# A change to a kernel

A Trainium2 kernel in Tile. Each change is traced through the code before it is run; then its result is given, and at the end why.

## The inputs

From the reference program:

~~~python
kernel_name = 'mk_adj_preln_d2_adj_64_8a1050'
~~~

The reference program's inputs, by name, type and shape:

~~~text
x: float32 [4096, 64]
adj: float32 [4096, 4096]
L0_gnn_weight: float32 [64, 64]
L0_gnn_bias: float32 [64]
L1_gnn_weight: float32 [64, 64]
L1_gnn_bias: float32 [64]
~~~

## The kernel

This version passes the check below. Parts that the changes do not touch are left out, as marked.

~~~python
import math
from contextlib import ExitStack
import numpy as np
import concourse.bass as bass
import concourse.tile as tile
from concourse import mybir
from concourse.masks import make_identity, make_lower_triangular
from concourse._compat import with_exitstack
F32 = mybir.dt.float32
BF16 = mybir.dt.bfloat16
F8 = mybir.dt.float8e4
AF = mybir.ActivationFunctionType
ALU = mybir.AluOpType
AX = mybir.AxisListType
PSUM = bass.MemoryType.PSUM
P = 128
LN_EPS = 1e-5
MIN_NORM = 1e-15
DEG_MIN = 1e-8
MAX_NEIGH = 100.0
CLIP2 = 2.0 * math.atanh(float(np.float32(1.0 - 1e-5)))
HALF_CLIP2 = float(np.float32(CLIP2 / 2.0))
CLIP2 = 2.0 * HALF_CLIP2
U_MIN = 2e-4
U_SLOPE = 2.0 * (2.0 / 3.0 - 8.0 / 15.0 * U_MIN)
Y_MIN = 2.0 ** -24
B_MIN = 1e-7
LN_SHIFT = 34
# ... lines 29 to 36 stand in the diff
    adj: bass.AP,
    w0: bass.AP,
    b0: bass.AP,
    w1: bass.AP,
    b1: bass.AP,
    out: bass.AP,
):
    nc = tc.nc
    N, D = x.shape
    NB = N // P
    SB = 4
    SW = SB * P
    NS = NB // SB
    DA = D + 2
    x_v = x.rearrange("(b p) c -> p b c", p=P)
    out_v = out.rearrange("(b p) c -> p b c", p=P)
    const = ctx.enter_context(tc.tile_pool(name="const", bufs=1))
    maskp = ctx.enter_context(tc.tile_pool(name="mask", bufs=1))
    vp = ctx.enter_context(tc.tile_pool(name="vp", bufs=1, space=bass.MemoryType.DRAM))
    nc.scalar.preload_act_table_set("natural_log_exp_and_others")
    ident = const.tile([P, P], F32, name="ident")
    make_identity(nc, ident)
    ones = const.tile([P, P], F32, name="ones")
    nc.vector.memset(ones, 1.0)
    shp_c = const.tile([P, 1], F32, name="shp_c")
    nc.vector.memset(shp_c, 0.5 * LN_SHIFT * LN2)
    shm_c = const.tile([P, 1], F32, name="shm_c")
    nc.vector.memset(shm_c, -0.5 * LN_SHIFT * LN2)
    low_c = const.tile([P, 1], F32, name="low_c")
    nc.vector.memset(low_c, U_SLOPE * U_MIN)
    one_deg = const.tile([P, D + 3], BF16, name="one_deg")
    nc.vector.memset(one_deg, 0.0)
    nc.vector.memset(one_deg[:, D + 2 : D + 3], 1.0)
    ident_b = const.tile([P, P], BF16, name="ident_b")
    nc.vector.tensor_copy(ident_b, ident)
    w0_sb = const.tile([D, D], F32, name="w0_sb")
    nc.scalar.dma_start(out=w0_sb, in_=w0)
    w1_sb = const.tile([D, D], F32, name="w1_sb")
    nc.scalar.dma_start(out=w1_sb, in_=w1)
    b0_sb = const.tile([P, D], F32, name="b0_sb")
    nc.scalar.dma_start(out=b0_sb, in_=b0.partition_broadcast(P))
    b1_sb = const.tile([P, D], F32, name="b1_sb")
    nc.scalar.dma_start(out=b1_sb, in_=b1.partition_broadcast(P))
    def cols(t, n=D):
        return t.unsqueeze(2).to_broadcast([t.shape[0], t.shape[1], n])
    def layernorm_relu(pool, xin, h, sq):
        mean = pool.tile([P, NB], F32, name="ln_mean")
        ve = pool.tile([P, NB], F32, name="ln_ve")
        r = pool.tile([P, NB], F32, name="ln_r")
        t = pool.tile([P, NB], F32, name="ln_t")
        nc.vector.tensor_reduce(mean, xin, AX.X, ALU.add)
        nc.vector.tensor_scalar(mean, mean, 1.0 / D, None, ALU.mult)
        nc.vector.tensor_tensor(h, xin, cols(mean), ALU.subtract)
        nc.scalar.activation(sq, h, AF.Square)
        nc.vector.tensor_reduce(ve, sq, AX.X, ALU.add)
        nc.vector.tensor_scalar(ve, ve, 1.0 / D, LN_EPS, ALU.mult, ALU.add)
        nc.scalar.activation(r, ve, AF.Ln)
        nc.scalar.activation(r, r, AF.Exp, scale=-0.5)
        nc.vector.tensor_tensor(t, r, r, ALU.mult)
        nc.vector.tensor_tensor(t, t, ve, ALU.mult)
        nc.vector.tensor_scalar(t, t, -0.5, 1.5, ALU.mult, ALU.add)
        nc.vector.tensor_tensor(r, r, t, ALU.mult)
        nc.vector.scalar_tensor_tensor(h, h, 0.0, cols(r), ALU.max, ALU.mult)
    masks = [maskp.tile([P, NB, SW], F8, name=f"mask{s}") for s in range(NS)]
    v_dram = vp.tile([N, D], F32, name="v_dram")
    with ExitStack() as l0:
        keep = l0.enter_context(tc.tile_pool(name="keep", bufs=1))
        hb = keep.tile([P, NB, DA + 1], F32, name="hb")
        lhs = keep.tile([DA, N], F32, name="lhs")
        bv = keep.tile([P, NB], F32, name="bv")
        ab = keep.tile([P, NB], F32, name="ab")
        rb = keep.tile([P, NB], F32, name="rb")
        sg = keep.tile([P, NB], F32, name="sg")
        nsg = keep.tile([P, NB], F32, name="nsg")
        kap = keep.tile([P, NB], F32, name="kap")
        with tc.tile_pool(name="prep", bufs=1) as prep, tc.tile_pool(
            name="prep_ps", bufs=2, space=PSUM
        ) as pps:
            xin = prep.tile([P, NB, D], F32, name="xin")
            nc.sync.dma_start(out=xin, in_=x_v)
            h = prep.tile([P, NB, D], F32, name="h")
            sq = prep.tile([P, NB, D], F32, name="sq")
            x2 = prep.tile([P, NB], F32, name="x2")
            layernorm_relu(prep, xin, h, sq)
            nc.scalar.activation(sq, h, AF.Square)
            nc.vector.tensor_reduce(x2, sq, AX.X, ALU.add)
            nc.vector.tensor_scalar(bv, x2, -1.0, 1.0, ALU.mult, ALU.add)
            nc.vector.tensor_scalar(ab, bv, -1.0, None, ALU.mult)
# ... lines 125 to 135 left out
            for g in range(NS):
                tp = pps.tile([P, SW], F32, name="tp")
# ... lines 138 to 140 left out
        adjp = l0.enter_context(tc.tile_pool(name="adjp", bufs=4))
# ... lines 142 to 145 left out
        fin = l0.enter_context(tc.tile_pool(name="fin", bufs=1))
        ps_u = l0.enter_context(tc.tile_pool(name="ps_u", bufs=2, space=PSUM))
        ps_a = l0.enter_context(tc.tile_pool(name="ps_a", bufs=2, space=PSUM))
        ps_g = l0.enter_context(tc.tile_pool(name="ps_g", bufs=2, space=PSUM))
        ps_m = l0.enter_context(tc.tile_pool(name="ps_m", bufs=2, space=PSUM))
# ... lines 151 to 156 left out
            tp = ps_m.tile([P, SW], F32, name="mi")
# ... lines 158 to 161 left out
            sp = ps_m.tile([P, SW], F32, name="mi")
# ... lines 163 to 174 left out
        def load(s, j):
            a_sb = adjp.tile([P, SB, P], F32, name="a_sb")
            nc.sync.dma_start(
                out=a_sb,
                in_=adj[bass.ts(s, SW), bass.ts(j, P)].rearrange("(b p) f -> p b f", p=P),
            )
            return a_sb
# ... lines 182 to 211 left out
        def transpose(t):
            a_ps = ps_a.tile([P, SW], BF16, name="a_ps")
            upper = t["a"].bitcast(BF16)
            for k in range(SB):
                nc.tensor.transpose(a_ps[:, bass.ts(k, P)], upper[:, k, 1 : 2 * P : 2], ident_b)
            nc.scalar.activation(masks[t["s"]][:, t["j"], :], a_ps, AF.Copy, saturate=False)
# ... lines 218 to 226 left out
            gs = fin.tile([DA + 1, SW], F32, name="gs")
            nc.scalar.copy(gs, gr["g"][0 : DA + 1, :])
            gp = ps_m.tile([P, SW], F32, name="mi")
# ... lines 230 to 234 left out
            kd = fin.tile([P, SB], F32, name="kd")
# ... lines 236 to 256 left out
            tp = ps_m.tile([P, SW], F32, name="mi")
            for k in range(SB):
                nc.tensor.transpose(tp[0:D, bass.ts(k, P)], tmp[:, k, :], ident)
            at = fin.tile([DA + 1, SW], F32, name="gs")
            nc.scalar.copy(at[0:D, :], tp[0:D, :])
            tr = ps_m.tile([P, SW], F32, name="mi")
# ... lines 263 to 277 left out
        tiles = [(s, j) for s in range(NS) for j in range(NB)]
        live = {}
# ... lines 280 to 302 left out
    l1 = ctx.enter_context(tc.tile_pool(name="l1", bufs=1))
    x1 = l1.tile([P, NB, D], F32, name="x1")
    sup = l1.tile([P, NB, 2 * D], BF16, name="sup")
    sup3 = l1.tile([P, NB, D], BF16, name="sup3")
    tri_f = l1.tile([P, P], F32, name="tri_f")
    make_lower_triangular(nc, tri_f, val=1.0, diag=False)
    nc.vector.scalar_tensor_tensor(tri_f, ident, -BIG, tri_f, ALU.mult, ALU.add)
    before = l1.tile([P, P], BF16, name="before")
    nc.vector.tensor_copy(before, tri_f)
    rest = l1.tile([P, P], BF16, name="rest")
    nc.vector.tensor_scalar(rest, tri_f, -1.0, 1.0, ALU.mult, ALU.add)
    w_c = l1.tile([P, 1], F32, name="w_c")
# ... lines 315 to 318 left out
    nc.gpsimd.iota(rows, pattern=[[P, NB]], base=0, channel_multiplier=1)
    with tc.tile_pool(name="mid", bufs=1) as mid, tc.tile_pool(name="mid2", bufs=2) as mid2, tc.tile_pool(
        name="mid_ps", bufs=2, space=PSUM
    ) as mps:
        nc.sync.dma_start(out=x1, in_=x_v)
        h = mid.tile([P, NB, D], F32, name="h1")
        sq = mid.tile([P, NB, D], F32, name="sq1")
        vn = mid.tile([P, NB], F32, name="vn")
        th = mid.tile([P, NB], F32, name="th")
        v_all = mid.tile([P, NB, D], F32, name="v_all")
        for b in range(NB):
            nc.gpsimd.indirect_dma_start(
                out=v_all[:, b, :],
                out_offset=None,
                in_=v_dram,
                in_offset=bass.IndirectOffsetOnAxis(ap=rows[:, b : b + 1], axis=0),
# ... lines 335 to 342 left out
        nc.vector.tensor_tensor(sq, v_all, cols(th), ALU.mult)
        nc.vector.tensor_tensor(x1, x1, sq, ALU.add)
        layernorm_relu(mid, x1, h, sq)
        for g in range(NS):
            bs = bass.ts(g, SB)
            tp = mps.tile([P, SW], F32, name="tp1")
            for k in range(SB):
                nc.tensor.transpose(tp[0:D, bass.ts(k, P)], h[:, g * SB + k, :], ident)
            ht = mid2.tile([D, SW], F32, name="ht")
            nc.scalar.copy(ht, tp[0:D, :])
            sp = mps.tile([P, SB, D], F32, name="sp1")
            for k in range(SB):
                nc.tensor.matmul(
                    sp[:, k, :], lhsT=ht[:, bass.ts(k, P)], rhs=w1_sb, start=True, stop=True
                )
            res = mid2.tile([P, SB, D], F32, name="res")
            nc.vector.tensor_copy(res, sp)
            parts = [sup[:, bs, 0:D], sup[:, bs, D : 2 * D], sup3[:, bs, :]]
            for n, part in enumerate(parts):
                nc.vector.tensor_copy(part, res)
                if n < 2:
                    nc.vector.tensor_tensor(res, res, part, ALU.subtract)
        nc.vector.tensor_tensor(x1, x1, b1_sb.unsqueeze(1).to_broadcast([P, NB, D]), ALU.add)
    wk = ctx.enter_context(tc.tile_pool(name="wk", bufs=8))
    fk = ctx.enter_context(tc.tile_pool(name="fk", bufs=2))
    def write(s, o_ps, pool):
        bs = bass.ts(s, SB)
        ot = fk.tile([P, SW], F32, name="ot")
        nc.scalar.mul(ot, o_ps, 2.0**W_SHIFT)
        rp = pool.tile([P, SW], F32, name=f"t{s % 4}")
        rpv = rp[:, 0 : SB * D].rearrange("p (k c) -> p k c", k=SB)
        for k in range(SB):
            nc.tensor.matmul(
                rpv[:, k, :], lhsT=ot[:, bass.ts(k, P)], rhs=pair, start=True, stop=True
            )
        o_sb = fk.tile([P, SB, D], F32, name="o_sb")
        nc.vector.tensor_tensor(o_sb, rpv, x1[:, bs, :], ALU.add)
        nc.sync.dma_start(out=out_v[:, bs, :], in_=o_sb)
    for half in range(2):
        with tc.tile_pool(name=f"ps_t{half}", bufs=1, space=PSUM) as ps_t, tc.tile_pool(
            name=f"ps_o{half}", bufs=1, space=PSUM
        ) as ps_o:
            groups = range(half * 4, half * 4 + 4)
            t_ps = {s: ps_t.tile([P, SW], F32, name=f"t{s % 4}") for s in groups}
            o_ps = {s: ps_o.tile([P, SW], F32, name=f"o{s % 4}") for s in groups}
            def gather(j, ws):
                for s, w in ws.items():
                    nc.tensor.matmul(
                        o_ps[s], lhsT=sup[:, j, :], rhs=w, start=(j == NB - 1), stop=(j == 0)
                    )
                for s, w in ws.items():
                    nc.tensor.matmul(
                        o_ps[s][0:D, :],
                        lhsT=sup3[:, j, :],
                        rhs=w,
                        start=False,
                        stop=(j == 0),
                        skip_group_check=True,
                    )
            with tc.manual_schedule():
                prev = None
                for j in reversed(range(NB)):
                    for s in groups:
                        nc.tensor.matmul(
                            t_ps[s],
                            lhsT=before,
                            rhs=masks[s][:, j, :],
                            start=(j == NB - 1),
                            stop=True,
                            skip_group_check=True,
                        )
                    if prev is not None:
                        gather(*prev)
                    ws = {}
                    for s in groups:
                        ws[s] = wk.tile([P, SW], BF16, name="w")
                        nc.scalar.activation(ws[s], t_ps[s], AF.Exp, bias=w_c, scale=-LN2)
                    if j:
                        for s in groups:
                            nc.tensor.matmul(
                                t_ps[s],
                                lhsT=rest,
                                rhs=masks[s][:, j, :],
                                start=False,
                                stop=False,
                                skip_group_check=True,
                            )
                    prev = (j, ws)
# ... lines 431 to 436 stand in the diff
    from concourse.bass_utils import run_bass_kernel_spmd as _run
    nc = _bacc.Bacc("TRN2", target_bir_lowering=False, num_devices=1)
    arrays, args = {}, []
    for name in _INS:
        a = np.ascontiguousarray(inputs[name])
        arrays[f"in_{name}"] = a
        args.append(
            nc.dram_tensor(f"in_{name}", a.shape, mybir.dt.from_np(a.dtype), kind="ExternalInput").ap()
        )
    args.append(nc.dram_tensor("out_0", (4096, 64), F32, kind="ExternalOutput").ap())
    with tile.TileContext(nc) as tc:
        kernel_body(tc, *args)
    r = _run(nc, [arrays], core_ids=[0])
    return r.results[0]["out_0"]
~~~

## The check

Each version is built for the chip and then run in the instruction-level simulator with its race detector on. The run must end, and the outputs must be finite and agree with the reference within bounds. A version can fail by a data race, a semaphore race, a deadlock, NaN or inf, wrong values, a read of memory that it has not written, or a refusal by the build. The simulator fills memory that was never written with NaN and refuses most reads of bytes that still belong to an earlier tile. Tile gives a tile its slot at its first write; tiles of one tag take their slots in the order in which the code first writes them, while other ready work may be reordered; a deadlock over slots is found when the kernel is built.

## Change 1, to the kernel above

~~~diff
--- before.py
+++ after.py
@@ -29,8 +29,23 @@
 LN2 = math.log(2.0)
 BIG = 128.0
 W_SHIFT = 26
+I32 = mybir.dt.int32
+F8W = mybir.dt.float8e5
+QB = 8
+GRP = 16
+CAND = 24
+ELL = 8
+EXTRA = 8
+TAILW = CAND - ELL + EXTRA
+SUB = 32
+REST = 64
+TB = 2
+MAXT = 3
+ROW1 = 4096.0
+W8_SHIFT = 15
+MAX_DEG = 30
 @with_exitstack
-def kernel_body(
+def dense_path(
     ctx: ExitStack,
     tc: tile.TileContext,
     x: bass.AP,
@@ -431,6 +446,688 @@
                 gather(*prev)
             for s in groups:
                 write(s, o_ps[s], ps_t)
+@with_exitstack
+def kernel_body(
+    ctx: ExitStack,
+    tc: tile.TileContext,
+    x: bass.AP,
+    adj: bass.AP,
+    w0: bass.AP,
+    b0: bass.AP,
+    w1: bass.AP,
+    b1: bass.AP,
+    out: bass.AP,
+):
+    nc = tc.nc
+    N, D = x.shape
+    NB = N // P
+    NQ = NB // QB
+    QR = QB * P
+    DT = D + 1
+    UC = 512
+    NU = N // UC
+    NG = N // GRP
+    GB = P // GRP
+    NSL = 2 * ELL + MAXT * TB
+    SB = 4
+    SW = SB * P
+    x_v = x.rearrange("(b p) c -> p b c", p=P)
+    out_v = out.rearrange("(b p) c -> p b c", p=P)
+    dram = ctx.enter_context(tc.tile_pool(name="dram", bufs=1, space=bass.MemoryType.DRAM))
+    tab_d = dram.tile([N, DT], F32, name="tab_d")
+    hp_d = dram.tile([N, 3 * DT], BF16, name="hp_d")
+    tl_d = [dram.tile([QB, P, TAILW], F32, name=f"tl_d{q}") for q in range(NQ)]
+    ta_d = [dram.tile([P, SUB], F32, name=f"ta_d{q}") for q in range(NQ)]
+    flag_d = dram.tile([1, 1], I32, name="flag_d")
+    def by_rows(t):
+        return t.rearrange("(b p) c -> p b c", p=P)
+    with ExitStack() as fast:
+        const = fast.enter_context(tc.tile_pool(name="const", bufs=1))
+        maskp = fast.enter_context(tc.tile_pool(name="mask", bufs=1))
+        nc.scalar.preload_act_table_set("natural_log_exp_and_others")
+        ident = const.tile([P, P], F32, name="ident")
+        make_identity(nc, ident)
+        ident_b = const.tile([P, P], BF16, name="ident_b")
+        nc.vector.tensor_copy(ident_b, ident)
+        shp_c = const.tile([P, 1], F32, name="shp_c")
+        nc.vector.memset(shp_c, 0.5 * LN_SHIFT * LN2)
+        shm_c = const.tile([P, 1], F32, name="shm_c")
+        nc.vector.memset(shm_c, -0.5 * LN_SHIFT * LN2)
+        w_c = const.tile([P, 1], F32, name="w_c")
+        nc.vector.memset(w_c, (W8_SHIFT - BIG) * LN2)
+        b0_sb = const.tile([P, D], F32, name="b0_sb")
+        nc.scalar.dma_start(out=b0_sb, in_=b0.partition_broadcast(P))
+        b1_sb = const.tile([P, D], F32, name="b1_sb")
+        nc.scalar.dma_start(out=b1_sb, in_=b1.partition_broadcast(P))
+        w0_sb = const.tile([D, D], F32, name="w0_sb")
+        nc.scalar.dma_start(out=w0_sb, in_=w0)
+        w1_sb = const.tile([D, D], F32, name="w1_sb")
+        nc.scalar.dma_start(out=w1_sb, in_=w1)
+        before = const.tile([P, P], BF16, name="before")
+        rest = const.tile([P, P], BF16, name="rest_b")
+        part_i = const.tile([P, 1], I32, name="part_i")
+        nc.gpsimd.iota(part_i, pattern=[[0, 1]], base=0, channel_multiplier=1)
+        grp_i = const.tile([P, 1], I32, name="grp_i")
+        nc.vector.tensor_scalar(grp_i, part_i, 4, None, ALU.logical_shift_right)
+        grp = const.tile([P, 1], F32, name="grp")
+        nc.vector.tensor_copy(grp, grp_i)
+        col8_i = const.tile([P, GB], I32, name="col8_i")
+        nc.gpsimd.iota(col8_i, pattern=[[1, GB]], base=0, channel_multiplier=0)
+        gm = const.tile([P, GB], F32, name="gm")
+        nc.vector.tensor_scalar(gm, col8_i, grp, None, ALU.is_equal)
+        pw_i = const.tile([P, 1], I32, name="pw_i")
+        nc.vector.tensor_scalar(pw_i, part_i, GRP - 1, None, ALU.bitwise_and)
+        nc.vector.tensor_scalar(pw_i, pw_i, 135, None, ALU.add)
+        nc.vector.tensor_scalar(pw_i, pw_i, 23, None, ALU.logical_shift_left)
+        pk = const.tile([P, GB], BF16, name="pk")
+        nc.vector.tensor_scalar(pk, gm, pw_i.bitcast(F32), None, ALU.mult)
+        gn = const.tile([1, 2 * NG], BF16, name="gn")
+        ones_r = const.tile([1, P], BF16, name="ones_r")
+        nc.vector.memset(ones_r, 1.0)
+        ones_c = const.tile([P, 1], F32, name="ones_c")
+        nc.vector.memset(ones_c, 1.0)
+        row_b = const.tile([P, 1], F32, name="row_b")
+        nc.vector.tensor_copy(row_b, part_i)
+        nc.vector.tensor_scalar(row_b, row_b, ROW1, ROW1 - 1.0, ALU.mult, ALU.add)
+        row128 = const.tile([P, P], F32, name="row128")
+        full = const.tile([P, NQ, 6], F32, name="full")
+        nc.vector.memset(full, 0.0)
+        bv = const.tile([P, NB], F32, name="bv")
+        kap = const.tile([P, NB], F32, name="kap")
+        srb = const.tile([P, NB], F32, name="srb")
+        deg = const.tile([P, NB], F32, name="deg")
+        ell_v = const.tile([P, NB, ELL], F32, name="ell_v")
+        ell_i = const.tile([P, NB, ELL], I32, name="ell_i")
+        tail_i = const.tile([P, NB, TB], I32, name="tail_i")
+        tail_r = const.tile([P, NB, TB], F32, name="tail_r")
+        acc = const.tile([P, NB, D], F32, name="acc")
+        nc.vector.memset(acc, 0.0)
+        def cols(t, n=D):
+            return t.unsqueeze(2).to_broadcast([t.shape[0], t.shape[1], n])
+        def layernorm_relu(pool, xin, h, sq):
+            nb = xin.shape[1]
+            mean = pool.tile([P, nb], F32, name="ln_mean")
+            ve = pool.tile([P, nb], F32, name="ln_ve")
+            r = pool.tile([P, nb], F32, name="ln_r")
+            t = pool.tile([P, nb], F32, name="ln_t")
+            nc.vector.tensor_reduce(mean, xin, AX.X, ALU.add)
+            nc.vector.tensor_scalar(mean, mean, 1.0 / D, None, ALU.mult)
+            nc.vector.tensor_tensor(h, xin, cols(mean), ALU.subtract)
+            nc.scalar.activation(sq, h, AF.Square)
+            nc.vector.tensor_reduce(ve, sq, AX.X, ALU.add)
+            nc.vector.tensor_scalar(ve, ve, 1.0 / D, LN_EPS, ALU.mult, ALU.add)
+            nc.scalar.activation(r, ve, AF.Ln)
+            nc.scalar.activation(r, r, AF.Exp, scale=-0.5)
+            nc.vector.tensor_tensor(t, r, r, ALU.mult)
+            nc.vector.tensor_tensor(t, t, ve, ALU.mult)
+            nc.vector.tensor_scalar(t, t, -0.5, 1.5, ALU.mult, ALU.add)
+            nc.vector.tensor_tensor(r, r, t, ALU.mult)
+            nc.vector.scalar_tensor_tensor(h, h, 0.0, cols(r), ALU.max, ALU.mult)
+        masks = [maskp.tile([P, NB + 1, QR], F8, name=f"mask{q}") for q in range(NQ)]
+        with tc.tile_pool(name="prep", bufs=1) as prep:
+            gn_i = prep.tile([1, 2 * NG], I32, name="gn_i")
+            nc.gpsimd.iota(gn_i, pattern=[[0, 2], [1, NG]], base=0, channel_multiplier=0)
+            nc.vector.tensor_copy(gn, gn_i)
+            row_i = prep.tile([P, P], I32, name="row_i")
+            nc.gpsimd.iota(row_i, pattern=[[1, P]], base=1, channel_multiplier=0)
+            nc.vector.tensor_copy(row128, row_i)
+            tri_f = prep.tile([P, P], F32, name="tri_f")
+            make_lower_triangular(nc, tri_f, val=1.0, diag=False)
+            nc.vector.scalar_tensor_tensor(tri_f, ident, -BIG, tri_f, ALU.mult, ALU.add)
+            nc.vector.tensor_copy(before, tri_f)
+            nc.vector.tensor_scalar(rest, tri_f, -1.0, 1.0, ALU.mult, ALU.add)
+            xin = prep.tile([P, NB, D], F32, name="xin")
+            nc.sync.dma_start(out=xin, in_=x_v)
+            tab = prep.tile([P, NB, DT], F32, name="tab")
+            sq = prep.tile([P, NB, D], F32, name="sq")
+            x2 = prep.tile([P, NB], F32, name="x2")
+            ab = prep.tile([P, NB], F32, name="ab")
+            sg = prep.tile([P, NB], F32, name="sg")
+            h = tab[:, :, 1:DT]
+            layernorm_relu(prep, xin, h, sq)
+            nc.scalar.activation(sq, h, AF.Square)
+            nc.vector.tensor_reduce(x2, sq, AX.X, ALU.add)
+            nc.vector.tensor_scalar(bv, x2, -1.0, 1.0, ALU.mult, ALU.add)
+            nc.vector.tensor_scalar(ab, bv, -1.0, None, ALU.mult)
+            nc.vector.scalar_tensor_tensor(ab, bv, B_MIN, ab, ALU.max, ALU.max)
+            nc.vector.reciprocal(ab, ab)
+            nc.vector.tensor_scalar(kap, bv, MIN_NORM, 0.5, ALU.max, ALU.mult)
+            nc.vector.tensor_tensor(kap, kap, ab, ALU.mult)
+            nc.vector.tensor_scalar(sg, bv, 0.0, 2.0, ALU.is_ge, ALU.mult)
+            nc.vector.scalar_tensor_tensor(srb, sg, -1.0, ab, ALU.add, ALU.mult)
+            nc.vector.tensor_copy(tab[:, :, 0], srb)
+            nc.sync.dma_start(out=by_rows(tab_d), in_=tab)
+            hp = prep.tile([P, NB, 3, DT], BF16, name="hp")
+            for n in range(3):
+                nc.vector.tensor_copy(hp[:, :, n, :], tab)
+                if n < 2:
+                    nc.vector.tensor_tensor(tab, tab, hp[:, :, n, :], ALU.subtract)
+            nc.sync.dma_start(out=by_rows(hp_d), in_=hp.rearrange("p b n c -> p b (n c)"))
+        adjp = fast.enter_context(tc.tile_pool(name="adjp", bufs=4))
+        gp = fast.enter_context(tc.tile_pool(name="gp", bufs=2))
+        blk = fast.enter_context(tc.tile_pool(name="blk", bufs=1))
+        blk2 = fast.enter_context(tc.tile_pool(name="blk2", bufs=2))
+        lst = fast.enter_context(tc.tile_pool(name="lst", bufs=1))
+        mid = fast.enter_context(tc.tile_pool(name="mid", bufs=1))
+        ps_a = fast.enter_context(tc.tile_pool(name="ps_a", bufs=2, space=PSUM))
+        ps_w = fast.enter_context(tc.tile_pool(name="ps_w", bufs=1, space=PSUM))
+        ps_t = fast.enter_context(tc.tile_pool(name="ps_t", bufs=1, space=PSUM))
+        ps_o = fast.enter_context(tc.tile_pool(name="ps_o", bufs=1, space=PSUM))
+        ps_s = fast.enter_context(tc.tile_pool(name="ps_s", bufs=1, space=PSUM))
+        ps_m = fast.enter_context(tc.tile_pool(name="ps_m", bufs=1, space=PSUM))
+        st = {}
+        def load(rb, n):
+            a_ps = ps_a.tile([P, 2, SB, P], BF16, name="a_ps")
+            for m in range(2):
+                a_sb = adjp.tile([P, UC], F32, name="a_sb")
+                c = 2 * n + m
+                nc.sync.dma_start(out=a_sb, in_=adj[bass.ts(rb, P), bass.ts(c, UC)])
+                upper = a_sb.bitcast(BF16)[:, 1 : 2 * UC : 2]
+                for k in range(SB):
+                    nc.tensor.transpose(a_ps[:, m, k, :], upper[:, bass.ts(k, P)], ident_b)
+            q, b = divmod(rb, QB)
+            nc.scalar.activation(
+                masks[q][:, 2 * SB * n : 2 * SB * n + 2 * SB, bass.ts(b, P)],
+                a_ps.rearrange("p m k f -> p (m k) f"),
+                AF.Copy,
+                saturate=False,
+            )
+        def pack(rb, n):
+            q, b = divmod(rb, QB)
+            if n == 0 and rb % 2 == 0:
+                st["words"] = ps_w.tile([P, 2, NG], F32, name="words")
+                nc.tensor.matmul(
+                    st["words"].rearrange("p k g -> p (k g)"), lhsT=ones_r, rhs=gn,
+                    start=True, stop=False,
+                )
+            words = st["words"]
+            for j in range(2 * SB * n, 2 * SB * n + 2 * SB):
+                nc.tensor.matmul(
+                    words[:, rb % 2, bass.ts(j, GB)],
+                    lhsT=masks[q][:, j, bass.ts(b, P)],
+                    rhs=pk,
+                    start=False,
+                    stop=True,
+                    skip_group_check=True,
+                )
+        def fetch_words(rb):
+            st["wsb"] = lst.tile([P, 2, NG], F32, name="wsb")
+            nc.scalar.copy(st["wsb"], st["words"])
+        def search(rb):
+            q, b = divmod(rb, QB)
+            if b == 0:
+                st["cand", q] = lst.tile([P, QB, CAND], F32, name="cand")
+            src = st["wsb"][:, rb % 2, :]
+            for r in range(CAND // 8):
+                top = st["cand", q][:, b, r * 8 : r * 8 + 8]
+                nc.vector.max(out=top, in_=src)
+                if r < CAND // 8 - 1:
+                    nc.vector.match_replace(
+                        out=src, in_to_replace=top, in_values=src, imm_value=0.0
+                    )
+        def ell_lists(rb):
+            q, b = divmod(rb, QB)
+            w = st["cand", q][:, b : b + 2, 0:ELL]
+            r2 = slice(rb, rb + 2)
+            ci = lst.tile([P, 2, ELL], I32, name="ci2")
+            e = lst.tile([P, 2, ELL], I32, name="e2")
+            kk = lst.tile([P, 2, ELL], F32, name="kk2")
+            t = lst.tile([P, 2, ELL], F32, name="t2")
+            nc.vector.tensor_copy(ci, w)
+            nc.vector.tensor_scalar(
+                ci, ci, NG - 1, 4, ALU.bitwise_and, ALU.logical_shift_left
+            )
+            nc.vector.tensor_scalar(e, w.bitcast(I32), 23, None, ALU.logical_shift_right)
+            nc.vector.tensor_scalar(kk, e, -134.0, None, ALU.add)
+            nc.vector.tensor_tensor(t, kk, ci, ALU.add)
+            nc.vector.scalar_tensor_tensor(ell_v[:, r2], kk, 0.0, t, ALU.is_gt, ALU.mult)
+            nc.vector.tensor_scalar(ell_i[:, r2], ell_v[:, r2], -1.0, 0.0, ALU.add, ALU.max)
+        def tail_split(q):
+            cand = st["cand", q]
+            fl = full[:, q, :]
+            bs = bass.ts(q, QB)
+            nc.vector.tensor_reduce(fl[:, 0:1], cand[:, :, CAND - 1], AX.X, ALU.max)
+            nc.vector.tensor_scalar(fl[:, 0:1], fl[:, 0:1], 1.0 / NG, None, ALU.mult)
+            NC = QB * CAND
+            scr = mid.tile([P, 6 * NC], F32, name="scr")
+            gf, e, p = (scr[:, n * NC : (n + 1) * NC].bitcast(I32) for n in range(3))
+            v3 = scr[:, 3 * NC :].rearrange("p (a n b) -> p a n b", a=QB, n=3)
+            w = cand.rearrange("p a b -> p (a b)")
+            nc.vector.tensor_copy(gf, w)
+            nc.vector.tensor_scalar(
+                gf, gf, NG - 1, 4, ALU.bitwise_and, ALU.logical_shift_left
+            )
+            kk = e.bitcast(F32)
+            t = p.bitcast(F32)
+            for n in range(3):
+                wi = w.bitcast(I32)
+                nc.vector.tensor_scalar(p, wi, 0x7F800000, None, ALU.bitwise_and)
+                nc.vector.tensor_scalar(e, wi, 23, None, ALU.logical_shift_right)
+                nc.vector.tensor_tensor(w, w, p.bitcast(F32), ALU.subtract)
+                nc.vector.tensor_scalar(kk, e, -134.0, None, ALU.add)
+                nc.vector.tensor_tensor(t, kk, gf, ALU.add)
+                nc.vector.scalar_tensor_tensor(
+                    v3[:, :, n, :],
+                    kk.rearrange("p (a b) -> p a b", a=QB),
+                    0.0,
+                    t.rearrange("p (a b) -> p a b", a=QB),
+                    ALU.is_gt,
+                    ALU.mult,
+                )
+            nc.vector.tensor_reduce(fl[:, 1:2], w, AX.X, ALU.max)
+            nc.vector.tensor_scalar(fl[:, 1:2], fl[:, 1:2], 1.0 / NG, None, ALU.mult)
+            ex = lst.tile([P, QB, EXTRA], F32, name="ex")
+            for b in range(QB):
+                nc.vector.max(
+                    out=ex[:, b, :], in_=v3[:, b, 1:3, :].rearrange("p a b -> p (a b)")
+                )
+            nc.vector.tensor_reduce(fl[:, 2:3], ex[:, :, EXTRA - 1], AX.X, ALU.max)
+            tl = lst.tile([P, QB, TAILW], F32, name="tl")
+            NL = CAND - ELL
+            first = v3[:, :, 0, ELL:CAND]
+            for dst, v in ((tl[:, :, 0:NL], first), (tl[:, :, NL:TAILW], ex)):
+                nc.vector.tensor_scalar(dst, v, row_b, None, ALU.add)
+                nc.vector.scalar_tensor_tensor(dst, v, 0.0, dst, ALU.is_gt, ALU.mult)
+            nc.sync.dma_start(out=tl_d[q].rearrange("b p e -> p b e"), in_=tl)
+            vf = v3.rearrange("p a n b -> p a (n b)")
+            nc.vector.tensor_scalar(vf, vf, 0.0, None, ALU.is_gt)
+            nc.vector.tensor_reduce(deg[:, bs], vf, AX.X, ALU.add)
+            nc.vector.tensor_reduce(fl[:, 3:4], deg[:, bs], AX.X, ALU.max)
+            nc.vector.tensor_scalar(fl[:, 3:4], fl[:, 3:4], 1.0 / MAX_DEG, None, ALU.mult)
+        def tail_first(q):
+            ti = lst.tile([P, 8 * TAILW], F32, name="ti")
+            nc.sync.dma_start(
+                out=ti, in_=tl_d[q].rearrange("b (g r) e -> (b g) (r e)", r=8)
+            )
+            ta = lst.tile([P, SUB], F32, name="ta")
+            for r in range(SUB // 8):
+                top = ta[:, r * 8 : r * 8 + 8]
+                nc.vector.max(out=top, in_=ti)
+                if r < SUB // 8 - 1:
+                    nc.vector.match_replace(
+                        out=ti, in_to_replace=top, in_values=ti, imm_value=0.0
+                    )
+            nc.vector.tensor_copy(full[:, q, 4:5], ta[:, SUB - 1 : SUB])
+            tac = lst.tile([P, 4, SUB // 4], F32, name="tac")
+            nc.vector.tensor_copy(tac, ta.rearrange("p (m k) -> p k m", k=4))
+            nc.sync.dma_start(out=ta_d[q], in_=tac.rearrange("p k m -> p (k m)"))
+        def tail_second(q):
+            M = SUB // 4
+            GW = P // 8
+            tb_i = lst.tile([4 * QB, GW * M], F32, name="tb_i")
+            src = ta_d[q].rearrange("(b g) (k m) -> k b g m", g=GW, k=4)
+            for k in range(4):
+                nc.sync.dma_start(
+                    out=tb_i[k * QB : (k + 1) * QB, :].rearrange("b (g m) -> b g m", g=GW),
+                    in_=src[k],
+                )
+            tb = lst.tile([4 * QB, REST], F32, name="tb")
+            for r in range(REST // 8):
+                top = tb[:, r * 8 : r * 8 + 8]
+                nc.vector.max(out=top, in_=tb_i)
+                if r < REST // 8 - 1:
+                    nc.vector.match_replace(
+                        out=tb_i, in_to_replace=top, in_values=tb_i, imm_value=0.0
+                    )
+            nc.vector.tensor_copy(full[0 : 4 * QB, q, 5:6], tb[:, REST - 1 : REST])
+            lt = ps_m.tile([REST, 4 * QB], F32, name="mi")
+            nc.tensor.transpose(lt, tb, ident[0 : 4 * QB, 0 : 4 * QB])
+            li = lst.tile([P, QB, TB], I32, name="li")
+            for n in range(2):
+                nc.vector.tensor_copy(
+                    li[n * 64 : n * 64 + 64],
+                    lt.rearrange("p (t n b) -> p n b t", t=TB, n=2)[:, n],
+                )
+            bs = bass.ts(q, QB)
+            nc.vector.tensor_scalar(tail_i[:, bs], li, N - 1, None, ALU.bitwise_and)
+            nc.vector.tensor_scalar(li, li, 12, None, ALU.logical_shift_right)
+            nc.vector.tensor_copy(tail_r[:, bs], li)
+        def fetch(u):
+            rb = u["ell"]
+            u["hi"] = hi = blk.tile([P, 2, D], F32, name="hi")
+            nc.sync.dma_start(out=hi, in_=by_rows(tab_d)[:, rb : rb + 2, 1:DT])
+            if u["tail"]:
+                t0, nt = u["tail"]
+                u["hr"] = hr = blk.tile([P, MAXT, 3 * DT], BF16, name="hr")
+                nc.sync.dma_start(out=hr[:, 0:nt, :], in_=by_rows(hp_d)[:, t0 : t0 + nt, :])
+        def gather(u):
+            rb = u["ell"]
+            g = u["g"] = gp.tile([P, NSL, DT], F32, name="g")
+            idx = [ell_i[:, rb + b, s : s + 1] for b in range(2) for s in range(ELL)]
+            if u["tail"]:
+                t0, nt = u["tail"]
+                idx += [tail_i[:, t0 + b, t : t + 1] for b in range(nt) for t in range(TB)]
+            for k, i in enumerate(idx):
+                nc.gpsimd.indirect_dma_start(
+                    out=g[:, k, :],
+                    out_offset=None,
+                    in_=tab_d,
+                    in_offset=bass.IndirectOffsetOnAxis(ap=i, axis=0),
+                )
+            u["ns"] = len(idx)
+        def tail_rows(u):
+            if not u["tail"]:
+                return
+            t0, nt = u["tail"]
+            nb = nt * TB
+            oh = u["oh"] = blk.tile([P, MAXT * TB, P], BF16, name="oh")
+            row = tail_r[:, t0 : t0 + nt].rearrange("p b t -> p (b t)")
+            nc.vector.tensor_tensor(
+                oh[:, 0:nb],
+                row128.unsqueeze(1).to_broadcast([P, nb, P]),
+                cols(row, P),
+                ALU.is_equal,
+            )
+            mp = ps_m.tile([P, MAXT * TB, P], BF16, name="mi")
+            for k in range(nb):
+                nc.tensor.transpose(mp[:, k, :], oh[:, k, :], ident_b)
+            mt = blk.tile([P, MAXT * TB, P], BF16, name="mt")
+            nc.scalar.copy(mt[:, 0:nb], mp[:, 0:nb])
+            sel = u["sel"] = ps_s.tile([P, MAXT * TB, DT], F32, name="sel")
+            for k in range(nb):
+                for n in range(3):
+                    nc.tensor.matmul(
+                        sel[:, k, :],
+                        lhsT=mt[:, k, :],
+                        rhs=u["hr"][:, k // TB, n * DT : n * DT + DT],
+                        start=(n == 0),
+                        stop=(n == 2),
+                    )
+        E2 = 2 * ELL
+        def differ(u):
+            g, rb, ns = u["g"], u["ell"], u["ns"]
+            d = u["d"] = blk.tile([P, NSL, DT], F32, name="d")
+            nc.vector.tensor_tensor(
+                d[:, 0:E2, 0:D].rearrange("p (b s) c -> p b s c", b=2),
+                g[:, 0:E2, 1:DT].rearrange("p (b s) c -> p b s c", b=2),
+                u["hi"].unsqueeze(2).to_broadcast([P, 2, ELL, D]),
+                ALU.subtract,
+            )
+            w = u["w"] = blk.tile([P, NSL], F32, name="w")
+            nc.vector.tensor_tensor(
+                w[:, 0:E2].rearrange("p (b s) -> p b s", b=2),
+                g[:, 0:E2, 0].rearrange("p (b s) -> p b s", b=2),
+                srb[:, rb : rb + 2].unsqueeze(2).to_broadcast([P, 2, ELL]),
+                ALU.mult,
+            )
+            if ns > E2:
+                sel = u["sel"][:, 0 : ns - E2]
+                nc.vector.tensor_tensor(
+                    d[:, E2:ns, 0:D], g[:, E2:ns, 1:DT], sel[:, :, 1:DT], ALU.subtract
+                )
+                nc.vector.tensor_tensor(w[:, E2:ns], g[:, E2:ns, 0], sel[:, :, 0], ALU.mult)
+            rj = u["rj"] = blk.tile([P, NSL], F32, name="rj")
+            gj = g[:, 0:ns, 0]
+            nc.vector.scalar_tensor_tensor(rj[:, 0:ns], gj, -1.0, gj, ALU.mult, ALU.max)
+            nc.scalar.activation(g[:, 0:ns, 1:DT], d[:, 0:ns, 0:D], AF.Square)
+        def weigh(u, stage):
+            d, ns = u["d"], u["ns"]
+            if stage == 0:
+                for n in ("u", "q_", "r", "dd", "s2"):
+                    u[n] = blk.tile([P, NSL], F32, name=n)
+            w, rj, uu, qq, r, dd, s2 = (
+                u[n][:, 0:ns] for n in ("w", "rj", "u", "q_", "r", "dd", "s2")
+            )
+            if stage == 0:
+                d2 = d[:, 0:ns, D]
+                nc.vector.tensor_reduce(d2, u["g"][:, 0:ns, 1:DT], AX.X, ALU.add)
+                nc.vector.tensor_tensor(w, w, d2, ALU.mult)
+                nc.vector.scalar_tensor_tensor(uu, w, -1.0, w, ALU.mult, ALU.max)
+                nc.vector.tensor_scalar(dd, uu, U_MIN, -U_SLOPE, ALU.min, ALU.mult)
+                nc.vector.tensor_scalar(uu, uu, U_MIN, None, ALU.max)
+                nc.vector.tensor_scalar(s2, w, 0.0, 2.0, ALU.is_ge, ALU.mult)
+                nc.vector.scalar_tensor_tensor(qq, s2, -1.0, uu, ALU.add, ALU.add)
+                nc.vector.scalar_tensor_tensor(qq, qq, Y_MIN, uu, ALU.max, ALU.mult)
+                nc.scalar.activation(qq, qq, AF.Ln, scale=2.0 ** -LN_SHIFT)
+                nc.scalar.activation(r, qq, AF.Exp, bias=shm_c, scale=-0.5)
+                nc.scalar.activation(qq, qq, AF.Exp, bias=shp_c, scale=0.5)
+                nc.vector.tensor_scalar(s2, s2, -HALF_CLIP2, CLIP2, ALU.mult, ALU.add)
+            elif stage == 1:
+                nc.vector.tensor_tensor(uu, uu, qq, ALU.add)
+                nc.scalar.activation(uu, uu, AF.Ln, bias=1.0, scale=2.0)
+            else:
+                nc.vector.scalar_tensor_tensor(uu, uu, CLIP2, s2, ALU.min, ALU.max)
+                nc.vector.tensor_tensor(r, uu, r, ALU.mult)
+                nc.vector.scalar_tensor_tensor(r, dd, U_SLOPE * U_MIN, r, ALU.add, ALU.add)
+                nc.vector.tensor_tensor(r, r, rj, ALU.mult)
+        def total(u):
+            d, rb, ns, r, s = u["d"], u["ell"], u["ns"], u["r"], u["g"]
+            q, b = divmod(rb, QB)
+            if b == 0:
+                st["y", q] = blk2.tile([P, QB, DT], F32, name="y")
+            if ns > E2:
+                t0, nt = u["tail"]
+                mr = blk.tile([P, MAXT * TB, P], F32, name="mr")
+                nc.vector.tensor_tensor(
+                    mr[:, 0 : nt * TB], u["oh"][:, 0 : nt * TB], cols(r[:, E2:ns], P), ALU.mult
+                )
+                ag = u["ag"] = ps_m.tile([P, MAXT, DT], F32, name="mi")
+                for k in range(nt * TB):
+                    nc.tensor.matmul(
+                        ag[:, k // TB, :], lhsT=mr[:, k, :], rhs=d[:, E2 + k, :],
+                        start=(k % TB == 0), stop=(k % TB == TB - 1),
+                    )
+            re = r[:, 0:E2]
+            nc.vector.scalar_tensor_tensor(
+                re, ell_v[:, rb : rb + 2].rearrange("p b s -> p (b s)"), 0.0, re,
+                ALU.is_gt, ALU.mult,
+            )
+            nc.vector.tensor_tensor(s[:, 0:E2], d[:, 0:E2], cols(re, DT), ALU.mult)
+            nc.vector.tensor_reduce(
+                st["y", q][:, b : b + 2, :],
+                s[:, 0:E2].rearrange("p (b s) c -> p b c s", b=2),
+                AX.X,
+                ALU.add,
+            )
+        def total_tail(u):
+            if u["tail"]:
+                t0, nt = u["tail"]
+                q, b = divmod(t0, QB)
+                y = st["y", q][:, b : b + nt, :]
+                nc.vector.tensor_tensor(y, y, u["ag"][:, 0:nt], ALU.add)
+        def product(src, w_sb, dst):
+            for g in range(QB // SB):
+                tp = ps_m.tile([P, SW], F32, name="mi")
+                for k in range(SB):
+                    nc.tensor.transpose(tp[0:D, bass.ts(k, P)], src[:, g * SB + k, :], ident)
+                ht = mid.tile([D, SW], F32, name="ht")
+                nc.scalar.copy(ht, tp[0:D, :])
+                sp = ps_m.tile([P, SB, D], F32, name="mi")
+                for k in range(SB):
+                    nc.tensor.matmul(
+                        sp[:, k, :], lhsT=ht[:, bass.ts(k, P)], rhs=w_sb, start=True, stop=True
+                    )
+                dst(g, sp)
+        def middle(q, stage):
+            bs = bass.ts(q, QB)
+            y = st["y", q]
+            v = y[:, :, 0:D]
+            if stage == 0:
+                scr = mid.tile([P, 6 * QB * CAND], F32, name="scr")
+                hq, xq = (
+                    scr[:, n * QB * D : (n + 1) * QB * D].rearrange("p (b c) -> p b c", b=QB)
+                    for n in range(2)
+                )
+                st["hq"], st["xq"] = hq, xq
+                nc.sync.dma_start(out=hq, in_=by_rows(tab_d)[:, bs, 1:DT])
+                nc.sync.dma_start(out=xq, in_=x_v[:, bs, :])
+                kd = mid.tile([P, QB], F32, name="kd")
+                ka = mid.tile([P, QB], F32, name="ka")
+                nc.vector.tensor_scalar(kd, deg[:, bs], DEG_MIN, None, ALU.max)
+                nc.vector.reciprocal(kd, kd)
+                nc.vector.tensor_tensor(kd, kd, kap[:, bs], ALU.mult)
+                nc.vector.tensor_tensor(ka, kd, bv[:, bs], ALU.mult)
+                nc.vector.tensor_tensor(kd, kd, y[:, :, D], ALU.mult)
+                nc.vector.tensor_tensor(v, v, cols(ka), ALU.mult)
+                nc.vector.tensor_tensor(hq, hq, cols(kd), ALU.mult)
+                nc.vector.tensor_tensor(v, v, hq, ALU.subtract)
+            elif stage == 1:
+                hq = st["hq"]
+                def add_b0(g, sp):
+                    nc.vector.tensor_tensor(
+                        hq[:, bass.ts(g, SB), :],
+                        sp,
+                        b0_sb.unsqueeze(1).to_broadcast([P, SB, D]),
+                        ALU.add,
+                    )
+                product(v, w0_sb, add_b0)
+            elif stage == 2:
+                hq, xq = st["hq"], st["xq"]
+                vn = mid.tile([P, QB], F32, name="vn")
+                th = mid.tile([P, QB], F32, name="th")
+                nc.scalar.activation(v, hq, AF.Square)
+                nc.vector.tensor_reduce(vn, v, AX.X, ALU.add)
+                nc.vector.tensor_scalar(vn, vn, MIN_NORM * MIN_NORM, None, ALU.max)
+                nc.scalar.activation(vn, vn, AF.Sqrt)
+                nc.scalar.activation(th, vn, AF.Tanh)
+                nc.vector.reciprocal(vn, vn)
+                nc.vector.tensor_tensor(th, th, vn, ALU.mult)
+                nc.vector.tensor_tensor(hq, hq, cols(th), ALU.mult)
+                nc.vector.tensor_tensor(xq, xq, hq, ALU.add)
+                layernorm_relu(mid, xq, hq, v)
+            else:
+                hq, xq = st["hq"], st["xq"]
+                sup = st["sup", q] = blk2.tile([P, QB, 3 * D], BF16, name="sup")
+                def split(g, sp):
+                    gs = bass.ts(g, SB)
+                    res = v[:, gs, :]
+                    nc.vector.tensor_copy(res, sp)
+                    for n in range(3):
+                        part = sup[:, gs, n * D : n * D + D]
+                        nc.vector.tensor_copy(part, res)
+                        if n < 2:
+                            nc.vector.tensor_tensor(res, res, part, ALU.subtract)
+                product(hq, w1_sb, split)
+                nc.vector.tensor_tensor(
+                    xq, xq, b1_sb.unsqueeze(1).to_broadcast([P, QB, D]), ALU.add
+                )
+                nc.vector.tensor_tensor(acc[:, bs, :], acc[:, bs, :], xq, ALU.add)
+        def ranks(p, j):
+            if j == NB - 1:
+                st["t", p] = ps_t.tile([P, 2, SW], F32, name="t")
+            t = st["t", p]
+            if j < NB - 1:
+                for n in range(2):
+                    nc.tensor.matmul(
+                        t[:, n, :], lhsT=rest, rhs=masks[p][:, j + 1, bass.ts(n, SW)],
+                        start=False, stop=False, skip_group_check=True,
+                    )
+            for n in range(2):
+                nc.tensor.matmul(
+                    t[:, n, :], lhsT=before, rhs=masks[p][:, j, bass.ts(n, SW)],
+                    start=(j == NB - 1), stop=True, skip_group_check=True,
+                )
+            nc.scalar.activation(
+                masks[p].bitcast(F8W)[:, j + 1, :],
+                t.rearrange("p n c -> p (n c)"),
+                AF.Exp,
+                bias=w_c,
+                scale=-LN2,
+                saturate=False,
+            )
+        def collect(q, p, n):
+            o = ps_o.tile([P, 2, 3 * D], F32, name="o")
+            for k in range(2):
+                for j in range(QB):
+                    nc.tensor.matmul(
+                        o[:, k, :],
+                        lhsT=masks[p].bitcast(F8W)[:, q * QB + j + 1, bass.ts(2 * n + k, P)],
+                        rhs=st["sup", q][:, j, :],
+                        start=(j == 0),
+                        stop=(j == QB - 1),
+                    )
+            red = lst.tile([P, 2, D], F32, name="red")
+            nc.vector.tensor_reduce(
+                red, o.rearrange("p k (n c) -> p k c n", n=3), AX.X, ALU.add
+            )
+            a = acc[:, p * QB + 2 * n : p * QB + 2 * n + 2, :].rearrange("p k c -> p (k c)")
+            nc.vector.scalar_tensor_tensor(
+                a, red.rearrange("p k c -> p (k c)"), 2.0**-W8_SHIFT, a, ALU.mult, ALU.add
+            )
+        def write(p, n):
+            b = p * QB + n * SB
+            nc.sync.dma_start(out=out_v[:, b : b + SB, :], in_=acc[:, b : b + SB, :])
+        plan = []
+        def at(when, fn, *args):
+            plan.append((when, len(plan), fn, args))
+        T0, TL = 6.0, 8.6
+        def loaded(rb):
+            return T0 + TL * (rb + 1)
+        for rb in range(NB):
+            for n in range(NU // 2):
+                t = T0 + TL * (rb + n / 4)
+                at(t, load, rb, n)
+                at(t + TL / 4 * 1.3, pack, rb, n)
+            if rb % 2:
+                at(loaded(rb) + 1.0, fetch_words, rb)
+                at(loaded(rb) + 2.0, search, rb - 1)
+                at(loaded(rb) + 4.2, search, rb)
+                at(loaded(rb) + 5.0, ell_lists, rb - 1)
+        for q in range(NQ):
+            t = loaded(q * QB + QB - 1) + 6.0
+            at(t, tail_split, q)
+            at(t + 12.0, tail_first, q)
+            at(t + 20.0, tail_second, q)
+        tails = {4: (0, 3), 5: (3, 3), 6: (6, 2)}
+        for q in range(1, NQ):
+            for n, (b, m) in enumerate(((0, 3), (3, 3), (6, 2))):
+                tails[4 + 3 * q + n] = (q * QB + b, m)
+        units = [{"ell": 2 * n, "tail": tails.get(n)} for n in range(NB // 2)]
+        t = 46.0
+        ready = {}
+        for n, u in enumerate(units):
+            start = max(t, loaded(u["ell"] + 1) + 6.0)
+            took = 1.26 * (E2 + (u["tail"][1] * TB if u["tail"] else 0))
+            t = start + took
+            at(start - 20.0 if n else 0.0, fetch, u)
+            at(start, gather, u)
+            at(t - 3.0, tail_rows, u)
+            at(t + 2.5, differ, u)
+            at(t + 5.0, weigh, u, 0)
+            at(t + 9.0, weigh, u, 1)
+            at(t + 10.5, weigh, u, 2)
+            at(t + 11.5, total, u)
+            at(t + 14.5, total_tail, u)
+            if u["tail"] and (u["tail"][0] + u["tail"][1]) % QB == 0:
+                q = u["tail"][0] // QB
+                for s in range(4):
+                    at(t + 15.0 + 3.0 * s, middle, q, s)
+                ready[q] = t + 27.0
+        made = {}
+        t = loaded(QB - 1) + 4.0
+        for p in range(NQ):
+            t = max(t, loaded(p * QB + QB - 1) + 4.0)
+            for j in reversed(range(NB)):
+                at(t, ranks, p, j)
+                t += 2.5
+            made[p] = t + 2.0
+        pairs = sorted(
+            (max(ready[q], made[p]), q, p) for q in range(NQ) for p in range(NQ)
+        )
+        t = 0.0
+        left = {p: NQ for p in range(NQ)}
+        for when, q, p in pairs:
+            t = max(t, when)
+            left[p] -= 1
+            for n in range(QB // 2):
+                at(t, collect, q, p, n)
+                t += 1.6
+                if left[p] == 0 and n % 2:
+                    at(t, write, p, n // 2)
+        with tc.manual_schedule():
+            for _, _, fn, args in sorted(plan, key=lambda e: e[:2]):
+                fn(*args)
+        fm = mid.tile([P, 1], F32, name="fm")
+        nc.vector.tensor_reduce(fm, full, AX.XY, ALU.max)
+        nc.vector.tensor_scalar(fm, fm, 1.0, None, ALU.is_ge)
+        fp = ps_m.tile([P, 1], F32, name="mi")
+        nc.tensor.matmul(fp[0:1, :], lhsT=fm, rhs=ones_c, start=True, stop=True)
+        fi = mid.tile([1, 1], I32, name="fi")
+        nc.vector.tensor_copy(fi, fp[0:1, :])
+        nc.sync.dma_start(out=flag_d, in_=fi)
+    full_lists = nc.values_load(flag_d[0:1, 0:1])
+    with tc.If(full_lists > 0):
+        dense_path(tc, x, adj, w0, b0, w1, b1, out)
 _INS = ["x", "adj", "L0_gnn_weight", "L0_gnn_bias", "L1_gnn_weight", "L1_gnn_bias"]
 def kernel(**inputs):
     import concourse.bacc as _bacc
~~~

### Trace

**Step 1. The hunks.**
- Constants: QB=8, GRP=16, CAND=24, ELL=8, TAILW=24, SUB=32, REST=64, TB=2, MAXT=3. The old body becomes `dense_path`.
- New `kernel_body`: DRAM tiles `tab_d`, `hp_d`, `tl_d`, `ta_d`, `flag_d`; pools `const`, `mask`, `prep`, `adjp`(4), `gp`(2), `blk`(1), `blk2`(2), `lst`(1), `mid`(1); six PSUM pools.
- Stage functions: `load`/`pack`/`search`/`ell_lists`, the `tail_*` functions, `fetch`/`gather`/`differ`/`weigh`/`total`, `middle`, `ranks`/`collect`/`write`.
- A timed `plan`, sorted and emitted under `tc.manual_schedule()`. Then a flag, `values_load` and `tc.If` around `dense_path`.

**Step 2. Space.**
PSUM: `a_ps` 2 banks, `words` 1, `t` 2, `o` 1, `sel` 1, `mi` 1, which is 8 of 8.
SBUF in bytes, small tiles rounded to 32:
- `const` about 15840 and masks 4·33·1024 = 135168, giving 151008.
- `adjp` 8192 gives 159200; `gp` 2·5728 gives 170656.
- `blk` (512+1184+1536+1536+5728+672+3072 = 14240) gives 184896.
- `blk2` 10304 gives 195200; `lst` 6464 gives 201664; `mid` 6976 gives 208640.

The limit is 224−16, about 208 KiB. It fits with about 4,200 to spare. During `prep` the total is about 192 KB.

**Step 3. Are the packed words exact?**
`pw_i` gives 2^(8+(p&15)). The word is a sum of bits 8..23 plus a group index 0..255, so 24 bits, exact in fp32. `gn` up to 255 is exact in bf16. The `gn` matmul starts the bank over all 512 columns, and later ones accumulate. Decoding: e−134 is column bit + 1, and empty groups give ≤0. Correct.

**Step 4. Are the masks safely overwritten in place?**
`ranks` at j=31 writes slice 32, a spare. At j=30 `rest` reads slice 31, then Exp writes slice 31. At j=0 it writes slice 1. `collect` reads `q * QB + j + 1`, the same offset. `pack` of the last row block of q comes at loaded+0.65, before `ranks` at loaded+4. That order holds.

**Step 5. Tail lists.**
Values are (p+1)·4096+col, below 2^20. `ti` is [128,192]. `tb_i` is 32 rows of 16·8 = 128. `lt` is [64,32], and `li` takes 64 partitions twice. Indices `& 4095` are in range, and an empty entry has row 0, which matches nothing in 1..128. Nothing is out of bounds.

**Step 6. Times.**
loaded(rb) = 6+8.6(rb+1). Unit 0: start 46, t = 66.16. Unit 1: start 66.16, t = 86.32. Unit 4: start 126.64, t = 154.36. Unit 5: t = 182.08. Unit 6: 207.28. Unit 7: 235.0. Unit 15: start 424.0, t = 449.2. After unit 0 each start equals the previous t.

**Step 7. The single `mi` slot: does anything fall between `total` and `total_tail`?**
`ag` lives from t+11.5 to t+14.5: unit 4 165.86–168.86, unit 6 218.78–221.78, unit 7 246.5–249.5, unit 9 299.42–302.42. `tail_second` is at 100.8, 169.6, 238.4, 307.2, all outside. `middle` begins at t+15, and the next `tail_rows` is at t+24.7 or later. No overlap is produced.

**Step 8. Other single slots.**
- `words`: the new tile is first written at loaded+2.795, and `fetch_words` is at loaded+1.
- `cand`: the next is at +19.2 after `tail_split` at +6.
- `scr`: `tail_split` 80.8, 149.6, 218.4, 287.2; `middle(0)` 222.28–231.28; `middle(1)` from 302.92. They are disjoint.
- `y` with two slots: y2 is written at 274.22, and y0 is last used at 231.28.
- `d`, `oh`: the previous reader is at t+11.5, before the next writer at t+24.7 or later.
- `g` has two slots, which is enough.

**Step 9. Is `hi` free when the next `fetch` writes it?**
`u["hi"] = hi = blk.tile([P, 2, D], F32, name="hi")` comes from `blk`, `bufs=1`. The writer is placed by `at(start - 20.0 if n else 0.0, fetch, u)`. The reader is `u["hi"].unsqueeze(2)` in `differ`, placed by `at(t + 2.5, differ, u)`.
- Unit 0: written at 0.0, read at 66.16+2.5 = 68.66.
- Unit 1: written at 66.16−20 = 46.16.

So the second `hi` is first written 22.5 units before the first `hi` is read. One slot must hold both, and the DMA of unit 1 has to wait for `differ(0)`.

**Step 10. Is that only a stall?**
The sync queue reaches `fetch(1)` at 46.16, behind which stand the adj loads of row block 5, from 6+8.6·5 = 49.0. On the Vector engine, ahead of `differ(0)` at 68.66, stands `search(4)` at loaded(5)+2 = 59.6. It reads `wsb`, copied from `words`, which needs row block 5 packed and hence those loads.
The cycle: `hi(1)` DMA waits for `differ(0)`; `differ(0)` stands behind `search(4)`; `search(4)` needs the row block 5 loads; they stand behind the `hi(1)` DMA. `tc.manual_schedule()` likely keeps each engine's work in the order emitted, so neither side can slip past. The block comes at `fetch(1)`.

**Step 11. Does `hr` have the same shape?**
It is also in `blk`. Unit 4 is fetched at 106.64 and read in `tail_rows` at 151.36. Unit 5 writes `hr` at 134.36. It is a second instance. Middle and last units repeat it for `hi`: unit 15 is fetched at 404.0, and `differ(14)` is at 426.5.

**Step 12. The end.**
`fm` and `fp` use free slots, and the flag goes through `flag_d`. How `values_load` treats a DRAM tile is not in the printed lines. It lies past the blockage.

**Step 13. Weighing.**
The arithmetic, shapes and space hold. The slot cycle over `hi` depends on no data and arises at the second unit of the plan. The residual doubt is how freely `manual_schedule` lets work move. The forecast is a deadlock over the `hi` slot, found at the build.

Verdict before the run: it deadlocks (chance of passing: 8 in 100).

### Result

The version deadlocked.

~~~text
DeadlockException: Deadlock detected!
Tile hi_750 (needed by I-751, InstDMACopy from kernel.py::788) is waiting for a slot of tag 'hi' (without tag= or offset=, a tile's tag is its name) of pool 'blk' (bufs=1); all of that tag's slots are held by hi_236.
If the tiles on a line above must be live at the same time, raise bufs= for their tag or give some of them another tag.
  line 1144, in kernel: with tile.TileContext(nc) as tc:
~~~

## Trying a fix

Step 9 found it: `hi_750`, wanted by I-751 (line 788), is the second unit's `hi`; `hi_236` is the first's, unread until 68.66. Fetching must follow the previous `differ`. `hr` needs the same, and `sup` slips likewise: the third comes at 392.56, while `collect` needs the first after 400.8.

~~~diff
--- before.py
+++ after.py
@@ -1080,5 +1080,5 @@
             took = 1.26 * (E2 + (u["tail"][1] * TB if u["tail"] else 0))
             t = start + took
-            at(start - 20.0 if n else 0.0, fetch, u)
+            at(start + 3.0 if n else 0.0, fetch, u)
             at(start, gather, u)
             at(t - 3.0, tail_rows, u)
@@ -1100,5 +1100,5 @@
             for j in reversed(range(NB)):
                 at(t, ranks, p, j)
-                t += 2.5
+                t += 2.0
             made[p] = t + 2.0
         pairs = sorted(
~~~

Each `fetch` now follows the previous `differ` by at least 0.5 and precedes its own `tail_rows`, so one slot of `hi` and `hr` serves. With `ranks` at 2.0, `made[3]` is 351.2 and both older `sup` tiles are finished by 364.0, before 392.56. No byte is added. What remains is risk past the plan: `values_load` of a DRAM tile, `dense_path` inside `tc.If`, and races or wrong values that the deadlock hid. Chance of passing: 73 in 100.

The patched version stopped with an error in the simulator.

~~~text
RuntimeError: Attempt to read from psum tensor words_266 but that data is in the middle of an accumulation group. 
~~~

### A second try, on top of the first

The run shows the first fault gone: the version was built, and the simulator now meets another that the deadlock hid. The message names `words_266`, which `pack` writes and `fetch_words` reads through `nc.scalar.copy`. Its first matmul, of `gn`, covers 2·256 = 512 columns with `start=True, stop=False`. Each later matmul covers 8 columns with `stop=True`, and 2·32 of them cover all 512. All are emitted before the read at loaded+1.0, the last at loaded+0.645. So only the wide opening group is never ended by a matmul of its own width; the narrow stops, likely, do not end it. The `stop=False` set this off. Here the opening matmul can end its own group. `sel`, `ag`, `o` and `t` end theirs at the width they began.

~~~diff
--- before.py
+++ after.py
@@ -639,5 +639,5 @@
                 nc.tensor.matmul(
                     st["words"].rearrange("p k g -> p (k g)"), lhsT=ones_r, rhs=gn,
-                    start=True, stop=False,
+                    start=True, stop=True,
                 )
             words = st["words"]
~~~

The `gn` matmul now closes its group, and the later ones add with `start=False`, the pattern `dense_path` already uses on `t_ps`. The Trainium skill's PSUM page says the last-matmul flag has no observable effect on the chip and leaves the written bits set, so the words still accumulate. No space changes. Faults further along remain possible: the list stages, the in-place `masks`, the flag read and `tc.If` have not yet been seen to run. Chance of passing: 70 in 100.

The patched version passed the check.

The version with both patches passes the check; nothing was run on a chip. The second one quiets the check: on the PSUM page's account the stop flag does nothing, so a chip would do the same with either setting. The first cures the `hi` wait by order, giving up fetching a unit's `hi` before the previous `differ`. Its `ranks` hunk, for `sup`, was not run alone, so is not proven. Which path gave the output is not shown.

## Why change 1 failed

The rule comes from the message and the stated check: tiles of one tag get slots in the order written, and a slot is free only after the last use of the tile that holds it. Before the change, the body that is now `dense_path` kept it for tag `w`: `gather(*prev)` precedes the next `ws`.

The second fault is known from two runs only: the simulator refused the read of a group opened with `stop=False` and followed by narrow `stop=True` matmuls, and accepted it when the opening matmul had `stop=True`. The narrow matmuls also carry `skip_group_check=True`, so the runs do not show whether their width or that argument kept their stops from ending the group.

On a chip. The build stops while the instructions are being ordered, so no program exists and nothing reaches a chip.

The trace in hindsight. Step 9 decided it, with the right slot, lines and times.

False: step 7, "the next `tail_rows` is at t+24.7 or later". A unit with a two-block tail takes 1.26·20 = 25.2, so the gap is 22.2. Step 8, "before the next writer at t+24.7 or later": `oh` is rewritten at t+22.2 at the earliest and `d` at t+22.66, where the next unit has no tail. Both conclusions stand.

Missed: `sup` has two slots. The third is written at 368.56+24 = 392.56, while `collect` of q=0, p=3 stands no earlier than 400.8 (78.8+4·80+2). That second slot cycle was mended together with the first and never run by itself. Step 3 also passed over the `stop=False` of the `gn` matmul, which the simulator refused once the build went through.

The first result settles the doubt about how freely `manual_schedule` moves work: not enough to avoid the `hi` wait. The patched version's pass shows that `values_load` of a DRAM tile is accepted, at least for this check.

To carry over. When work is emitted from a timed plan under `tc.manual_schedule()`, compute for each tag the time of the (n + bufs)th first write and of the nth tile's last use. If that use, and the last use of every other tile that then holds a slot of the tag, in turn needs work that stands behind the waiting write, as `differ(0)` did here, the build finds a deadlock.
